# A change to a kernel

A Trainium2 kernel in Tile for eight cores. Each change is traced through the code before it is run; then its result is given, and at the end why.

## The inputs

From the reference program:

~~~python
kernel_name = 'mk_prb_d1_jaxref_r4_92fa31'
~~~

The reference program's inputs, by name, type and shape, before any split over the cores:

~~~text
L0_attn_x: bfloat16 [2, 1024, 512]
L0_attn_Wq: bfloat16 [512, 512]
L0_attn_Wk: bfloat16 [512, 512]
L0_attn_Wv: bfloat16 [512, 512]
L0_attn_Wo: bfloat16 [512, 512]
L0_ffn_router_weight: bfloat16 [8, 512]
L0_ffn_e_score_correction_bias: bfloat16 [8]
L0_ffn_gate_w: bfloat16 [8, 352, 512]
L0_ffn_up_w: bfloat16 [8, 352, 512]
L0_ffn_down_w: bfloat16 [8, 512, 352]
L0_ffn_shared_gate_w: bfloat16 [704, 512]
L0_ffn_shared_up_w: bfloat16 [704, 512]
L0_ffn_shared_down_w: bfloat16 [512, 704]
~~~

## The kernel

This version passes the check below.

~~~python
import concourse.bass as bass
from concourse import masks, mybir
BF = mybir.dt.bfloat16
F32 = mybir.dt.float32
ALU = mybir.AluOpType
ACTF = mybir.ActivationFunctionType
AX = mybir.AxisListType
GROUPS = [list(range(8))]
T = 1024
NT = 8
D = 512
KB = 4
E = 8
IE = 88
IS = 176
FH = E * IE + IS
NF = 7
HD = 32
def input_shard_spec():
    q = ("core_b", "hbm")
    return {
        "L0_attn_x": ("core_a", None, None),
        "L0_attn_Wq": (q, None),
        "L0_attn_Wk": (q, None),
        "L0_attn_Wv": (q, None),
        "L0_attn_Wo": (None, q),
        "L0_ffn_gate_w": (None, q, None),
        "L0_ffn_up_w": (None, q, None),
        "L0_ffn_down_w": (None, None, q),
        "L0_ffn_shared_gate_w": (q, None),
        "L0_ffn_shared_up_w": (q, None),
        "L0_ffn_shared_down_w": (None, q),
    }
def frows(t):
    return min(128, FH - 128 * t)
def kernel(tc, ins, outs):
    nc = tc.nc
    out = outs[0]
    x = ins["L0_attn_x"][0]
    cwD = nc.dram_tensor("cw_bounce", [E, T], BF)
    from contextlib import ExitStack
    with ExitStack() as st:
        cst = st.enter_context(tc.sbuf_pool(name="cst", bufs=1))
        big = st.enter_context(tc.sbuf_pool(name="big", bufs=1))
        wk = st.enter_context(tc.sbuf_pool(name="wk", bufs=3))
        pp = st.enter_context(tc.sbuf_pool(name="pp", bufs=4))
        ps = st.enter_context(tc.psum_pool(name="ps", bufs=1))
        def mm(shape, dt=F32, name="mm"):
            return ps.tile(shape, dt, name=name, tag="mm", bufs=4)
        def sp(shape, name="sp"):
            return ps.tile(shape, F32, name=name, tag="sp", bufs=2)
        xs = big.tile([128, NT, D], BF, name="xs")
        xv = x.rearrange("(t p) f -> p t f", p=128)
        for i in range(4):
            nc.sync.dma_start(out=xs[:, 2 * i:2 * i + 2, :], in_=xv[:, 2 * i:2 * i + 2, :])
        wT = big.tile([128, 3, KB, 128], BF, name="wT")
        for i, n in enumerate(("Wq", "Wk", "Wv")):
            nc.sync.dma_start_transpose(out=wT[:, i], in_=ins["L0_attn_" + n][:, :])
        seed = cst.tile([128, 1], F32, name="seed")
        nc.vector.memset(seed[:], 0.0)
        nc.scalar.activation(seed[:], seed[:], ACTF.Silu)
        rw = cst.tile([E, D], BF, name="rw")
        nc.scalar.dma_start(out=rw[:], in_=ins["L0_ffn_router_weight"][:, :])
        bias_b = cst.tile([128, E], BF, name="bias_b")
        nc.scalar.dma_start(out=bias_b[:], in_=ins["L0_ffn_e_score_correction_bias"][:].partition_broadcast(128))
        guT = big.tile([128, 2, KB, FH], BF, name="guT")
        for c0 in (0, E * IE // 2):
            for i, name in enumerate(("gate_w", "up_w")):
                flat = ins["L0_ffn_" + name][:, :, :].rearrange("e i d -> (e i) d")
                c1 = c0 + E * IE // 2
                nc.sync.dma_start_transpose(out=guT[:, i, :, c0:c1], in_=flat[c0:c1, :])
        for i, name in enumerate(("gate_w", "up_w")):
            nc.sync.dma_start_transpose(out=guT[:, i, :, E * IE:FH], in_=ins["L0_ffn_shared_" + name][:, :])
        woT = big.tile([128, D], BF, name="woT")
        nc.sync.dma_start_transpose(out=woT[:].unsqueeze(1), in_=ins["L0_attn_Wo"][:, :])
        dn = big.tile([128, KB, 128 * NF], BF, name="dn")
        dT = big.tile([128, NF, D], BF, name="dT")
        dw = ins["L0_ffn_down_w"]
        nc.gpsimd.memset(dn[:, :, FH:128 * NF], 0.0)
        for b in range(KB):
            nc.sync.dma_start(
                out=dn[:, b, 0:E * IE].rearrange("p (e j) -> p e j", e=E),
                in_=dw[:, 128 * b:128 * b + 128, :].rearrange("e p j -> p e j"))
        nc.sync.dma_start(out=dn[:, :, E * IE:FH],
                          in_=ins["L0_ffn_shared_down_w"][:, :].rearrange("(b p) f -> p b f", p=128))
        for b in range(KB):
            nc.sync.dma_start_transpose(out=dT[:, :, 128 * b:128 * b + 128], in_=dn[:, b, :])
        ident = cst.tile([128, 128], BF, name="ident")
        masks.make_identity(nc, ident[:])
        mhalf = cst.tile([128, NT], F32, name="mhalf")
        nc.gpsimd.memset(mhalf[:], -0.5)
        ident4 = cst.tile([128, 128], BF, name="ident4")
        nc.gpsimd.tensor_scalar(out=ident4[:], in0=ident[:], scalar1=0.25, scalar2=None, op0=ALU.mult)
        ones = cst.tile([128, 32], BF, name="ones")
        nc.vector.memset(ones[:], 1.0)
        neg1 = cst.tile([128, 128], BF, name="neg1")
        nc.vector.memset(neg1[:], -1.0)
        mA = cst.tile([128, 4, 128], BF, name="mA")
        mB = cst.tile([128, 32], BF, name="mB")
        tA = cst.tile([128, 4, 128], BF, name="tA")
        tB = cst.tile([128, 32], BF, name="tB")
        i32 = cst.tile([128, 32], BF, name="i32")
        def build_masks():
            for tl in (mA, tA):
                nc.gpsimd.memset(tl[:].rearrange("p a b -> p (a b)").bitcast(F32), 0.0)
            nc.gpsimd.memset(mB[:], -30000.0)
            nc.gpsimd.memset(tB[:], -30000.0)
            for g in range(4):
                r = slice(32 * g, 32 * g + 32)
                nc.gpsimd.affine_select(out=mB[r, :], in_=mB[r, :], pattern=[[1, 32]], compare_op=ALU.is_ge,
                                        fill=0.0, base=0, channel_multiplier=-1)
                nc.gpsimd.affine_select(out=tB[r, :], in_=tB[r, :], pattern=[[-1, 32]], compare_op=ALU.is_ge,
                                        fill=0.0, base=0, channel_multiplier=1)
            with nc.allow_low_precision("sums of a one and zeros"):
                nc.vector.tensor_reduce(out=i32[:], in_=ident[:].rearrange("p (g c) -> p c g", g=4), axis=AX.X,
                                        op=ALU.add)
            for b in range(4):
                nc.vector.tensor_copy(mA[:, b, 32 * b:32 * b + 31], i32[:, 1:32])
                nc.vector.tensor_copy(tA[:, b, 32 * b + 1:32 * b + 32], i32[:, 0:31])
                if b > 0:
                    nc.vector.tensor_copy(mA[:, b, 0:32 * b], i32[:, 0:1].broadcast_to([128, 32 * b]))
                if b < 3:
                    nc.vector.tensor_copy(tA[:, b, 32 * b + 32:128], i32[:, 31:32].broadcast_to([128, 96 - 32 * b]))
        qT = big.tile([128, T], BF, name="qT")
        kT = big.tile([128, T], BF, name="kT")
        vS = big.tile([128, NT, 128], BF, name="vS")
        mx = big.tile([128, NT, 128], BF, name="mx")
        mT = big.tile([128, T], BF, name="mT")
        order = tc.manual_schedule(engines={mybir.EngineType.PE})
        st.enter_context(order)
        rwT = cst.tile([128, KB, E], BF, name="rwT")
        def warm(n):
            pt = mm([128, 128], F32, "warm")
            for i in range(n):
                nc.tensor.matmul(pt[:], lhsT=ident[:], rhs=ident[:], start=True, stop=True)
        def router_weights():
            pt = mm([128, KB, E], BF, "pt")
            for k in range(KB):
                nc.tensor.transpose(pt[:, k, :], rw[:, 128 * k:128 * k + 128], ident[0:E, 0:E])
            nc.scalar.copy(rwT[:], pt[:])
        xnT = big.tile([128, KB, T], BF, name="xnT")
        mv = cst.tile([128, NT, 2], F32, name="mv")
        rstd = cst.tile([128, NT], F32, name="rstd")
        lg = mm([128, NT, E], F32, "lg")
        stt = cst.tile([128, NT, 6], F32, name="stt")
        xn = big.tile([128, NT, D], BF, name="xn")
        nmn = cst.tile([128, NT], F32, name="nmn")
        junk = [cst.tile([128, D], BF, name=f"junk{i}") for i in range(2)]
        RD = D ** -0.5
        def stats(t):
            nc.vector.bn_stats(stt[:, t, :], xs[:, t, :])
            nc.vector.bn_aggr(mv[:, t, :], stt[:, t, :])
        def stats_act(t):
            nc.scalar.activation(junk[0][:], xs[:, t, :], ACTF.Identity, scale=-RD / D, accum_out=nmn[:, t:t + 1])
            nc.scalar.activation(junk[1][:], xs[:, t, :], ACTF.Square, scale=RD, bias=nmn[:, t:t + 1],
                                 accum_out=mv[:, t, 1:2])
        def mean_act(t):
            nc.gpsimd.tensor_scalar(out=mv[:, t, 0:1], in0=nmn[:, t:t + 1], scalar1=-1.0 / RD, scalar2=None,
                                    op0=ALU.mult)
        def ln_rstd(a, b):
            ts = slice(a, b)
            nc.gpsimd.tensor_scalar(out=rstd[:, ts], in0=mv[:, ts, 1], scalar1=1e-5, scalar2=None, op0=ALU.add)
            nc.gpsimd.tensor_tensor(rstd[:, ts], rstd[:, ts], mhalf[:, ts], ALU.pow)
        def norm(t):
            nc.vector.tensor_scalar(out=xn[:, t, :], in0=xs[:, t, :], scalar1=mv[:, t, 0:1], scalar2=rstd[:, t:t + 1],
                                    op0=ALU.subtract, op1=ALU.mult)
        def xn_trans(t, evac=nc.scalar.copy):
            pt = mm([128, KB, 128], BF, "pt")
            for k in range(KB):
                nc.tensor.transpose(pt[:, k, :], xn[:, t, 128 * k:128 * k + 128], ident[:])
            evac(xnT[:, :, 128 * t:128 * t + 128], pt[:])
        part_qk = [sp([128, 2, 512], "qk") for _ in range(2)]
        part_v = {}
        def proj_qk(j):
            n, c = j // 2, 256 * (j % 2)
            for i in range(2):
                for k in range(KB):
                    nc.tensor.matmul(part_qk[i][:, n, c:c + 256], lhsT=wT[:, i, k, :],
                                     rhs=xnT[:, k, 256 * j:256 * j + 256], start=(k == 0), stop=(k == KB - 1))
        def evac_q(n):
            nc.scalar.mul(qT[:, 512 * n:512 * n + 512], part_qk[0][:, n, :], HD ** -0.5)
        def evac_k(n):
            nc.vector.tensor_copy(kT[:, 512 * n:512 * n + 512], part_qk[1][:, n, :])
        def proj_v(j, evac=nc.scalar.copy):
            n = j // 2
            if j % 2 == 0:
                part_v[n] = mm([128, 4, 128], F32, "vp")
            vp = part_v[n]
            for t in (2 * j, 2 * j + 1):
                for k in range(KB):
                    nc.tensor.matmul(vp[:, t % 4, :], lhsT=xnT[:, k, 128 * t:128 * t + 128],
                                     rhs=wT[:, 2, k, :], start=(k == 0), stop=(k == KB - 1))
            if j % 2:
                evac(vS[:, 4 * n:4 * n + 4, :], vp[:])
        def router(t):
            for k in range(KB):
                nc.tensor.matmul(lg[:, t, :], lhsT=xnT[:, k, 128 * t:128 * t + 128], rhs=rwT[:, k, :],
                                 start=(k == 0), stop=(k == KB - 1))
        gtie = cst.tile([128, NT, 4], F32, name="gtie")
        etie = cst.tile([128, NT, E], F32, name="etie")
        ezer = cst.tile([128, NT, E], F32, name="ezer")
        CWB = big.tile([128, NF - 1, T], BF, name="CWB")
        def tie_breaks():
            nc.gpsimd.iota(etie[:], pattern=[[0, NT], [1, E]], base=0, channel_multiplier=0,
                           allow_small_or_imprecise_dtypes=True)
            nc.gpsimd.tensor_scalar(out=gtie[:], in0=etie[:, :, 0:4], scalar1=-2.0 ** -22, scalar2=None, op0=ALU.mult)
            nc.gpsimd.tensor_scalar(out=ezer[:], in0=etie[:], scalar1=-1e-30, scalar2=None, op0=ALU.mult)
            nc.gpsimd.tensor_scalar(out=etie[:], in0=etie[:], scalar1=-2.0 ** -22, scalar2=1.0, op0=ALU.mult, op1=ALU.add)
            nc.gpsimd.memset(CWB[64:128, 5, :].bitcast(F32), 1.001937866210938)
        pend = {}
        def row_max(qt, chunks=(0, 1)):
            w = 128 * (qt + 1)
            qs = slice(128 * qt, 128 * qt + 128)
            for ci in chunks:
                c = 512 * ci
                if c >= w:
                    continue
                wc = min(512, w - c)
                diag = c + wc == w
                s = [sp([128, 2, 512], "smax") for _ in range(2)]
                for h in range(4):
                    r = slice(32 * h, 32 * h + 32)
                    nc.tensor.matmul(s[h // 2][:, h % 2, 0:wc], lhsT=qT[r, qs], rhs=kT[r, c:c + wc],
                                     start=True, stop=not diag, tile_position=(32 * h, 0))
                if diag:
                    for b in range(4):
                        for h in range(4):
                            r = slice(32 * h, 32 * h + 32)
                            o = wc - 128 + 32 * b
                            nc.tensor.matmul(s[h // 2][:, h % 2, o:o + 32], lhsT=mA[r, b, :], rhs=mB[r, :],
                                             start=False, stop=b == 3, tile_position=(32 * h, 0))
                if w <= 512:
                    dst = [mx[:, qt, 0:64:32], mx[:, qt, 64:128:32]]
                else:
                    m = wk.tile([128, 4], F32, name="mpart", bufs=4)
                    pend.setdefault(qt, []).append(m)
                    dst = [m[:, 0:2], m[:, 2:4]]
                for a in range(2):
                    nc.vector.tensor_reduce(out=dst[a], in_=s[a][:, :, 0:wc], axis=AX.X, op=ALU.max)
                if len(pend.get(qt, ())) == 2:
                    nc.vector.tensor_tensor(mx[:, qt, 0:128:32], pend[qt][0][:], pend[qt][1][:], ALU.max)
        def max_rows(q0, q1):
            pt = mm([128, 2, 128], BF, "ptm")
            for i, qt in enumerate((q0, q1)):
                nc.tensor.transpose(pt[:, i, :], mx[:, qt, :], ident[:])
            nc.vector.tensor_copy(mT[:, 128 * q0:128 * q1 + 128], pt[:].rearrange("p a b -> p (a b)"))
        ET = mybir.EngineType
        with tc.manual_schedule(engines={ET.PE, ET.DVE, ET.Activation, ET.Pool}):
            build_masks()
            nc.gpsimd.memset(mx[:].rearrange("p a b -> p (a b)").bitcast(F32), 0.0)
            warm(44)
            for t in (1, 3):
                stats_act(t)
            stats(0)
            ln_rstd(0, 1)
            stats(2)
            mean_act(1)
            ln_rstd(1, 3)
            stats(4)
            norm(0)
            norm(1)
            norm(2)
            mean_act(3)
            ln_rstd(3, 5)
            stats(5)
            ln_rstd(5, 6)
            norm(3)
            stats(7)
            norm(4)
            stats(6)
            ln_rstd(6, 8)
            norm(5)
            xn_trans(0)
            warm(4)
            xn_trans(1)
            warm(4)
            xn_trans(2)
            proj_qk(0)
            xn_trans(3)
            router_weights()
            proj_v(0)
            proj_qk(1)
            xn_trans(4)
            norm(6)
            norm(7)
            proj_v(1)
            xn_trans(5)
            evac_q(0)
            for t in range(4):
                router(t)
            xn_trans(6, nc.vector.tensor_copy)
            evac_k(0)
            proj_qk(2)
            xn_trans(7)
            proj_v(2)
            for t in range(4, NT):
                router(t)
            proj_qk(3)
            evac_q(1)
            evac_k(1)
            proj_v(3)
            tie_breaks()
        R3 = [128, NT, E]
        score = cst.tile(R3, F32, name="score")
        nc.scalar.activation(score[:], lg[:], ACTF.Tanh, scale=0.5)
        nc.vector.tensor_scalar(out=score[:], in0=score[:], scalar1=0.5, scalar2=0.5, op0=ALU.mult, op1=ALU.add)
        sfc = cst.tile(R3, F32, name="sfc")
        nc.vector.tensor_tensor(sfc[:], score[:], bias_b[:].unsqueeze(1).broadcast_to(R3), ALU.add)
        sft = cst.tile(R3, F32, name="sft")
        nc.vector.tensor_tensor(sft[:], sfc[:], etie[:], ALU.mult)
        def top2(v, n, nm):
            sh = [128, NT, n]
            m1 = wk.tile([128, NT], F32, name=nm + "m1")
            nc.vector.tensor_reduce(out=m1[:], in_=v[:], axis=AX.X, op=ALU.max)
            o1 = wk.tile(sh, F32, name=nm + "o1")
            nc.vector.tensor_tensor(o1[:], v[:], m1[:].unsqueeze(2).broadcast_to(sh), ALU.is_equal)
            nc.vector.scalar_tensor_tensor(out=o1[:], in0=o1[:], scalar=-3e38, in1=v[:], op0=ALU.mult, op1=ALU.add)
            m2 = wk.tile([128, NT], F32, name=nm + "m2")
            nc.vector.tensor_reduce(out=m2[:], in_=o1[:], axis=AX.X, op=ALU.max)
            sl = wk.tile(sh, F32, name=nm + "s")
            nc.vector.tensor_tensor(sl[:], v[:], m2[:].unsqueeze(2).broadcast_to(sh), ALU.is_ge)
            return sl
        gsum = cst.tile([128, NT, 4], F32, name="gsum")
        sv = sfc[:].rearrange("p t (g s) -> p t g s", s=2)
        nc.vector.tensor_tensor(gsum[:], sv[:, :, :, 0], sv[:, :, :, 1], ALU.add)
        gab = cst.tile([128, NT, 4], F32, name="gab")
        nc.vector.scalar_tensor_tensor(out=gab[:], in0=gsum[:], scalar=-1.0, in1=gsum[:], op0=ALU.mult, op1=ALU.max)
        nc.vector.tensor_tensor(gab[:], gab[:], gtie[:], ALU.mult)
        nc.vector.tensor_tensor(gsum[:], gsum[:], gab[:], ALU.add)
        gsel = top2(gsum, 4, "g")
        msk = cst.tile(R3, F32, name="msk")
        nc.vector.tensor_tensor(msk[:].rearrange("p t (g s) -> p t g s", s=2),
                                sft[:].rearrange("p t (g s) -> p t g s", s=2),
                                gsel[:].unsqueeze(3).broadcast_to([128, NT, 4, 2]), ALU.mult)
        nc.vector.tensor_tensor(msk[:], msk[:], ezer[:], ALU.add)
        esel = top2(msk, E, "e")
        wsel = cst.tile(R3, F32, name="wsel")
        nc.vector.tensor_tensor(wsel[:], score[:], esel[:], ALU.mult)
        wsum = cst.tile([128, NT], F32, name="wsum")
        nc.vector.tensor_reduce(out=wsum[:], in_=wsel[:], axis=AX.X, op=ALU.add)
        nc.vector.tensor_scalar(out=wsum[:], in0=wsum[:], scalar1=1e-20, scalar2=None, op0=ALU.add)
        wrec = cst.tile([128, NT], F32, name="wrec")
        nc.vector.reciprocal(wrec[:], wsum[:])
        cw = cst.tile([128, E, NT], BF, name="cw")
        nc.vector.scalar_tensor_tensor(out=cw[:].rearrange("p e t -> p t e"), in0=wsel[:], scalar=2.5,
                                       in1=wrec[:].unsqueeze(2).broadcast_to(R3), op0=ALU.mult, op1=ALU.mult)
        def spread_weights():
            pt = mm([64, 128], BF, "ptc")
            nc.tensor.transpose(pt[:], cw[:].rearrange("p e t -> p (e t)"), ident[:])
            cwT = cst.tile([64, 128], BF, name="cwT")
            nc.vector.tensor_copy(cwT[:], pt[:])
            nc.sync.dma_start(out=cwD.rearrange("e (t p) -> (e t) p", p=128), in_=cwT[:])
            for t in range(NF - 1):
                f = 128 * t
                while f < min(128 * t + 128, E * IE):
                    e = f // IE
                    f2 = min((e + 1) * IE, 128 * t + 128)
                    nc.sync.dma_start(out=CWB[f - 128 * t:f2 - 128 * t, t, :],
                                      in_=cwD[e:e + 1, :].broadcast_to([f2 - f, T]))
                    f = f2
        hT = big.tile([128, NF, T], BF, name="hT")
        def ffn_up(t, n, pool):
            r = frows(t)
            cs = slice(512 * n, 512 * n + 512)
            gu = []
            for i in range(2):
                g = mm([128, 512], F32, "gu")
                for k in range(KB):
                    nc.tensor.matmul(g[0:r, :], lhsT=guT[:, i, k, 128 * t:128 * t + r], rhs=xnT[:, k, cs],
                                     start=(k == 0), stop=(k == KB - 1))
                gu.append(g)
            a = wk.tile([128, 512], BF, name="sil", bufs=4)
            nc.scalar.activation(a[0:r, :], gu[0][0:r, :], ACTF.Silu)
            if pool:
                b = wk.tile([128, 512], BF, name="ub", bufs=3)
                nc.scalar.copy(b[:], gu[1][:])
                nc.gpsimd.tensor_tensor(hT[:, t, cs], a[:], b[:], ALU.mult)
            else:
                nc.vector.tensor_tensor(hT[0:r, t, cs], a[0:r, :], gu[1][0:r, :], ALU.mult)
        chunks = [(0, 0), (1, 0), (2, 0), (3, 0), (4, 0), (4, 1), (5, 0), (5, 1), (6, 0), (6, 1), (7, 0), (7, 1)]
        extra = {3: spread_weights, 6: lambda: max_rows(0, 1), 7: lambda: max_rows(2, 3), 10: lambda: max_rows(4, 5),
                 13: lambda: max_rows(6, 7)}
        up = [(t, n) for n in range(2) for t in range(NF)]
        unweighted = []
        for i, (t, n) in enumerate(up):
            ffn_up(t, n, i in (0, 1, 2, 4, 8, 10, 11))
            if t < NF - 1:
                unweighted.append((t, slice(512 * n, 512 * n + 512)))
            if i < len(chunks):
                row_max(chunks[i][0], (chunks[i][1],))
            if i in extra:
                extra[i]()
            if i >= 3:
                for tw, cs in unweighted:
                    nc.gpsimd.tensor_tensor(hT[:, tw, cs], hT[:, tw, cs], CWB[:, tw, cs], ALU.mult)
                unweighted = []
        pTs, pOs, oTs = {}, {}, {}
        def scores_t(blk, jp):
            q0 = 256 * blk
            pT = pTs[blk, jp] = pp.tile([128, 4, 512], BF, name="pT", bufs=4)
            diag = jp == blk
            s = [sp([128, 2, 512], "sT") for _ in range(2)]
            rows = [slice(32 * h, 32 * h + 32) for h in range(4)]
            kj = [slice(256 * jp, 256 * jp + 128), slice(256 * jp + 128, 256 * jp + 256)]
            def o(h, a, b):
                return s[h // 2][:, h % 2, a:b]
            for h in range(4):
                m = mT[32 * h:32 * h + 1, q0:q0 + 256]
                if diag:
                    rhs = m.rearrange("p (a b) -> p a b", a=2).unsqueeze(2).broadcast_to([1, 2, 2, 128])
                    dst = s[h // 2][:, h % 2, :].rearrange("p (a c b) -> p a c b", a=2, c=2)
                else:
                    rhs = m.unsqueeze(1).broadcast_to([1, 2, 256])
                    dst = s[h // 2][:, h % 2, :].rearrange("p (a b) -> p a b", a=2)
                nc.tensor.matmul(dst, lhsT=neg1[32 * h:32 * h + 1, :], rhs=rhs, start=True, stop=False,
                                 tile_position=(32 * h, 0))
            c0 = 128 if diag else 0
            for h in range(4):
                nc.tensor.matmul(o(h, c0, c0 + 256), lhsT=kT[rows[h], kj[0]], rhs=qT[rows[h], q0:q0 + 256],
                                 start=False, stop=False, tile_position=(32 * h, 0))
            for h in range(4):
                nc.tensor.matmul(o(h, c0 + 256, 512), lhsT=kT[rows[h], kj[1]], rhs=qT[rows[h], q0 + c0:q0 + 256],
                                 start=False, stop=not diag, tile_position=(32 * h, 0))
            if diag:
                for off in (128, 384):
                    for b in range(4):
                        for h in range(4):
                            c = off + 32 * b
                            nc.tensor.matmul(o(h, c, c + 32), lhsT=tA[rows[h], b, :], rhs=tB[rows[h], :],
                                             start=False, stop=off == 384 and b == 3, tile_position=(32 * h, 0))
            for a in range(2):
                nc.scalar.activation(pT[:, 2 * a:2 * a + 2, c0:512], s[a][:, :, c0:512], ACTF.Exp)
        open_y, done, ready, ychs = {}, [], set(), {}
        YS = 288
        def down_gen():
            for tt in range(NT):
                if tt < NT - 1:
                    y = mm([128, D], F32, "y")
                    parts = [(y[:], slice(0, D))]
                else:
                    y = [sp([128, 2, 512], "y") for _ in range(2)]
                    parts = [(y[0][:, 0, 0:YS], slice(0, YS)), (y[1][:, 0, 0:D - YS], slice(YS, D))]
                open_y[tt] = parts
                for t in range(NF):
                    r = frows(t)
                    for o, cs in parts:
                        nc.tensor.matmul(o, lhsT=hT[0:r, t, 128 * tt:128 * tt + 128], rhs=dT[0:r, t, cs],
                                         start=(t == 0), stop=False)
                    if t == NF - 1 and tt < NT - 2:
                        done.append(tt)
                    yield
                if tt >= NT - 2:
                    for o, cs in parts:
                        nc.tensor.matmul(o, lhsT=ident4[:], rhs=xs[:, tt, cs], start=False, stop=False)
                    yield
        downs = down_gen()
        def project(tt):
            blk, half = tt // 2, tt % 2
            if half == 0:
                ychs[blk] = wk.tile([128, 2, D], BF, name="ych", bufs=2)
            (y, _), = open_y.pop(tt)
            nc.tensor.matmul(y, lhsT=oTs[blk][:, 128 * half:128 * half + 128], rhs=woT[:], start=False, stop=True)
            nc.vector.scalar_tensor_tensor(out=ychs[blk][:, half, :], in0=xs[:, tt, :], scalar=0.25, in1=y,
                                           op0=ALU.mult, op1=ALU.add)
            if half == 1:
                scatter(blk)
                todo.append((reduce, blk))
        def fill(n):
            for _ in range(n):
                if done and done[0] // 2 in ready:
                    project(done.pop(0))
                elif len(done) < 2:
                    next(downs, None)
        def pv(blk, jp):
            pT = pTs[blk, jp]
            if jp == 0:
                pOs[blk] = [mm([128, 256], F32, "po") for _ in range(2)]
            nj = 2 * blk + 2
            for den in (1, 0):
                for j in (2 * jp, 2 * jp + 1):
                    a = 128 if j == nj - 1 else 0
                    c = 256 * (j % 2) + (128 if jp == blk else 0)
                    for h in range(4):
                        nc.tensor.matmul(pOs[blk][den][32 * h:32 * h + 32, a:256],
                                         lhsT=ones[:] if den else vS[:, j, 32 * h:32 * h + 32],
                                         rhs=pT[:, h, c:c + 256 - a],
                                         start=(j == 0), stop=(j == nj - 1), tile_position=(0, 32 * h))
            if jp == blk:
                rc = wk.tile([128, 256], F32, name="rc", bufs=2)
                oT = oTs[blk] = wk.tile([128, 256], BF, name="oT", bufs=2)
                halves = [slice(128 * half, 128 * half + 128) for half in range(2)]
                for group in [halves] if blk < 3 else [[hs] for hs in halves]:
                    for hs in group:
                        nc.vector.reciprocal(rc[:, hs], pOs[blk][1][:, hs])
                    for hs in group:
                        nc.vector.tensor_tensor(oT[:, hs], pOs[blk][0][:, hs], rc[:, hs], ALU.mult)
        recvs, fins = {}, {}
        for blk in range(3):
            recvs[blk] = big.tile([128, 8, 2, 64], BF, name=f"recv{blk}")
            fins[blk] = big.tile([128, 2, 2, 8, 64], BF, name=f"fin{blk}")
        for half in range(2):
            recvs['l', half] = big.tile([128, 8, 64], BF, name=f"recvl{half}")
            fins['l', half] = big.tile([128, 2, 8, 64], BF, name=f"finl{half}")
        def send(i, dst, src, **pattern):
            inc = cc.remote_dma_broadcast_einops(dst[:], src[:], remote_sem=cc.sems[i], **pattern)
            cc.wait_inc(cc.sems[i], inc, acquire=[dst[:]])
        def scatter(blk):
            send(2 * blk, recvs[blk], ychs[blk], rearrange="R p t (S f) -> S p R t f")
        def reduce(blk):
            red = wk.tile([128, 2, 2, 64], BF, name="red", bufs=2)
            rv = recvs[blk][:].rearrange("p (b r) t f -> p b r t f", b=2)
            t2 = wk.tile([128, 2, 2, 2, 64], F32, name="t2", bufs=2)
            eng = nc.vector if blk == 2 else nc.gpsimd
            eng.tensor_tensor(t2[:], rv[:, :, 0:2], rv[:, :, 2:4], ALU.add)
            eng.tensor_tensor(red[:], t2[:, :, 0], t2[:, :, 1], ALU.add)
            send(2 * blk + 1, fins[blk], red, repeat="R p b t f -> S p b t R f")
        def store(blk):
            for b in range(2):
                nc.sync.dma_start(
                    out=out[b, 256 * blk:256 * blk + 256].rearrange("(t p) f -> p t f", p=128),
                    in_=fins[blk][:, b].rearrange("p t r f -> p t (r f)"))
        def last_project(half):
            tt = NT - 2 + half
            ych = ychs[tt, 'l'] = wk.tile([128, D], BF, name="ychl", bufs=2)
            for i, (y, cs) in enumerate(open_y[tt]):
                nc.tensor.matmul(y, lhsT=oTs[3][:, 128 * half:128 * half + 128], rhs=woT[:, cs], start=False, stop=True)
                if half == 0 or i == 1:
                    nc.scalar.copy(ych[:, cs], y)
                else:
                    nc.vector.tensor_copy(ych[:, cs], y)
        def last_scatter(half):
            send(6 + half, recvs['l', half], ychs[NT - 2 + half, 'l'], rearrange="R p (S f) -> S p R f")
        def last_gather(half):
            red = wk.tile([128, 2, 64], BF, name="redl", bufs=2)
            rv = recvs['l', half][:].rearrange("p (b r) f -> p b r f", b=2)
            t2 = wk.tile([128, 2, 2, 64], F32, name="t2l", bufs=2)
            nc.vector.tensor_tensor(t2[:], rv[:, :, 0:2], rv[:, :, 2:4], ALU.add)
            nc.vector.tensor_tensor(red[:], t2[:, :, 0], t2[:, :, 1], ALU.add)
            send(8 + half, fins['l', half], red, repeat="R p b f -> S p b R f")
        def last_store(half):
            r0 = T - 256 + 128 * half
            (nc.sync, nc.scalar)[half].dma_start(
                out=out[:, r0:r0 + 128].rearrange("b p f -> p b f"),
                in_=fins['l', half][:].rearrange("p b r f -> p b (r f)"))
        st.enter_context(tc.manual_schedule(engines={mybir.EngineType.PE, mybir.EngineType.DVE}))
        cc = st.enter_context(tc.collective(
            replica_groups=GROUPS, sems=10, shared_outs=[b[:] for b in [*recvs.values(), *fins.values()]]))
        rounds = [(b, j) for b in range(4) for j in range(b + 1)]
        ydown = [8, 4, 8, 6, 6, 5, 7, 6, 3, 3, 8]
        todo = []
        for i in range(len(rounds) + 1):
            now, todo = todo, []
            if i < len(rounds):
                scores_t(*rounds[i])
            n = ydown[i]
            if i > 0:
                blk, jp = rounds[i - 1]
                if jp == 0 and blk > 0:
                    ready.add(blk - 1)
                    fill(2)
                    n -= 2
                pv(blk, jp)
            if i == len(rounds):
                fill(n - 4)
                last_project(0)
                last_scatter(0)
                n = 4
            fill(n)
            for f, blk in now:
                f(blk)
                if f is reduce:
                    todo.append((store, blk))
        last_project(1)
        last_scatter(1)
        for f in (last_gather, last_store):
            for half in range(2):
                f(half)
        for f, blk in todo:
            f(blk)
~~~

## The check

Each version is built for the chip and then run in the instruction-level simulator with its race detector on. The run must end, and the outputs must be finite and agree with the reference within bounds. A version can fail by a data race, a semaphore race, a deadlock, NaN or inf, wrong values, a read of memory that it has not written, or a refusal by the build. The simulator fills memory that was never written with NaN and refuses most reads of bytes that still belong to an earlier tile. Tile gives a tile its slot at its first write; tiles of one tag take their slots in the order in which the code first writes them, while other ready work may be reordered; a deadlock over slots is found when the kernel is built.

## Change 1, to the kernel above

~~~diff
--- before.py
+++ after.py
@@ -126,7 +126,7 @@
         vS = big.tile([128, NT, 128], BF, name="vS")
         mx = big.tile([128, NT, 128], BF, name="mx")
         mT = big.tile([128, T], BF, name="mT")
-        order = tc.manual_schedule(engines={mybir.EngineType.PE})
+        order = tc.manual_schedule(engines={mybir.EngineType.PE, mybir.EngineType.Pool})
         st.enter_context(order)
         rwT = cst.tile([128, KB, E], BF, name="rwT")
         def warm(n):
@@ -348,7 +348,7 @@
             pt = mm([64, 128], BF, "ptc")
             nc.tensor.transpose(pt[:], cw[:].rearrange("p e t -> p (e t)"), ident[:])
             cwT = cst.tile([64, 128], BF, name="cwT")
-            nc.vector.tensor_copy(cwT[:], pt[:])
+            nc.scalar.copy(cwT[:], pt[:])
             nc.sync.dma_start(out=cwD.rearrange("e (t p) -> (e t) p", p=128), in_=cwT[:])
             for t in range(NF - 1):
                 f = 128 * t
@@ -369,31 +369,32 @@
                     nc.tensor.matmul(g[0:r, :], lhsT=guT[:, i, k, 128 * t:128 * t + r], rhs=xnT[:, k, cs],
                                      start=(k == 0), stop=(k == KB - 1))
                 gu.append(g)
-            a = wk.tile([128, 512], BF, name="sil", bufs=4)
+            a = wk.tile([128, 512], BF, name="sil", bufs=6)
             nc.scalar.activation(a[0:r, :], gu[0][0:r, :], ACTF.Silu)
             if pool:
-                b = wk.tile([128, 512], BF, name="ub", bufs=3)
-                nc.scalar.copy(b[:], gu[1][:])
-                nc.gpsimd.tensor_tensor(hT[:, t, cs], a[:], b[:], ALU.mult)
+                b = wk.tile([128, 512], BF, name="ub", bufs=6)
+                nc.scalar.copy(b[0:r, :], gu[1][0:r, :])
+                nc.gpsimd.tensor_tensor(hT[0:r, t, cs], a[0:r, :], b[0:r, :], ALU.mult)
             else:
                 nc.vector.tensor_tensor(hT[0:r, t, cs], a[0:r, :], gu[1][0:r, :], ALU.mult)
         chunks = [(0, 0), (1, 0), (2, 0), (3, 0), (4, 0), (4, 1), (5, 0), (5, 1), (6, 0), (6, 1), (7, 0), (7, 1)]
-        extra = {3: spread_weights, 6: lambda: max_rows(0, 1), 7: lambda: max_rows(2, 3), 10: lambda: max_rows(4, 5),
+        extra = {2: spread_weights, 6: lambda: max_rows(0, 1), 7: lambda: max_rows(2, 3), 10: lambda: max_rows(4, 5),
                  13: lambda: max_rows(6, 7)}
         up = [(t, n) for n in range(2) for t in range(NF)]
         unweighted = []
         for i, (t, n) in enumerate(up):
-            ffn_up(t, n, i in (0, 1, 2, 4, 8, 10, 11))
+            if i in extra:
+                extra[i]()
+            ffn_up(t, n, i in (0, 1, 2, 3, 4, 5, 6, 8, 10))
             if t < NF - 1:
                 unweighted.append((t, slice(512 * n, 512 * n + 512)))
             if i < len(chunks):
                 row_max(chunks[i][0], (chunks[i][1],))
-            if i in extra:
-                extra[i]()
-            if i >= 3:
-                for tw, cs in unweighted:
-                    nc.gpsimd.tensor_tensor(hT[:, tw, cs], hT[:, tw, cs], CWB[:, tw, cs], ALU.mult)
-                unweighted = []
+            for tw, cs in unweighted[:2 if i > 6 else 1] if i > 4 else []:
+                nc.gpsimd.tensor_tensor(hT[:, tw, cs], hT[:, tw, cs], CWB[:, tw, cs], ALU.mult)
+                unweighted.remove((tw, cs))
+        for tw, cs in unweighted:
+            nc.gpsimd.tensor_tensor(hT[:, tw, cs], hT[:, tw, cs], CWB[:, tw, cs], ALU.mult)
         pTs, pOs, oTs = {}, {}, {}
         def scores_t(blk, jp):
             q0 = 256 * blk
~~~

### Trace

1. The diff, hunk by hunk.
 - (a) `order` covers {PE, Pool} instead of {PE}.
 - (b) The `cwT` evacuation moves from `nc.vector.tensor_copy` to `nc.scalar.copy` (reads PSUM tag "mm", writes SBUF).
 - (c) "sil" goes from 4 to 6 bufs and "ub" from 3 to 6. The pool branch is cut to partitions `0:r`.
 - (d) `spread_weights` moves from key 3 to key 2.
 - (e) `extra[i]()` runs before `ffn_up`. The pool set becomes (0,1,2,3,4,5,6,8,10).
 - (f) CWB multiplies on `hT` are drained one or two per trip from i=5, with a final loop for the rest.

2. Hunk (c), shapes. FH = 8·88+176 = 880, so `frows(6)` = 880−768 = 112, and the other t give 128. The pool set now holds i=6, which is (t=6, n=0). The matmul writes `g[0:r, :]`, Silu writes `a[0:r, :]`, the copy reads `gu[1][0:r, :]` and writes `b[0:r, :]`, and the Pool product reads both on 0:112. Would the old full-height form have read unwritten rows 112..127? It would, but the new slices stop at r. `down_gen` reads `hT[0:r, t, ...]`, again 112 rows. No unwritten byte is read.

3. Operand legality. The Pool product takes `hT`, `a` and `b`, all SBUF bf16, so the Trainium skill's PSUM page, which bars GpSimd from PSUM, is respected: ACT brings `gu[1]` into `b` first. In (b) ScalarE reads a bf16 PSUM tile [64,128] and writes SBUF bf16. The same page allows any read dtype at element alignment, and its 4-byte rule concerns PSUM writes, which this copy does not make.

4. Space. Each "sil" or "ub" buffer is 512·2 = 1024 bytes a partition, so growth is 5 KiB. The large pool: xs 8192, wT 3072, guT 14080, woT 1024, dn 7168, dT 7168, five 2048-byte tiles 10240, xnT 8192, xn 8192, CWB 12288, hT 14336, recv 6144+2048, fin 12288+4096. The sum is 118528 bytes. pT adds 16384, and the wk and cst tiles add a few tens of KiB. The total lies well under the roughly 208 KiB usable. PSUM stays 4·2 KiB + 2·4 KiB.

5. Hunk (f), run by hand. Pairs are appended at t<6.
 - i=0..4: nothing is drained.
 - i=5: the list is (0..5, n0); `[:1]` drains (0,0).
 - i=6: t=6 is not appended; (1,0) drains.
 - i=7: (0,1) is appended; (2,0),(3,0) drain.
 - i=8: (1,1) is appended; (4,0),(5,0) drain.
 - i=9: (2,1) is appended; (0,1),(1,1) drain.
 - i=10: (3,1) is appended; (2,1),(3,1) drain.
 - i=11: (4,1) drains. i=12: (5,1) drains. i=13: the list is empty.
 
 The slice `[:k]` is a copy, so `remove` during iteration skips nothing, and tuples of an int and a slice compare equal. All 12 pairs are weighted once, and the tail loop runs zero trips.

6. Does any weighting precede its product? (2,1) is written by DVE at i=9 (not in the pool set) and weighted at i=10. (4,1) is written by DVE at i=11 earlier in the same trip. (3,1) is a Pool product in trip 10 ahead of the multiply. Each is a read of `hT` bytes written earlier in code, so Tile adds the dependence. Same-engine Pool pairs use the same partitions.

7. CWB before the first multiply. The first reader is at i=5; `spread_weights` runs at i=2, writing rows by DMA from `cwD`. For t=5, f runs 640..704, giving CWB rows 0..63; rows 64..127 come from `tie_breaks`, where the fp32 pattern of 1.00193787 is a pair of bf16 ones. Every row has a writer earlier in code.

8. Hunks (d), (e): sources ready in code order? `cw` is complete before the loop. `max_rows(0,1)` at i=6 needs `row_max` of trips 0,1; `max_rows(2,3)` at i=7 needs trips 2,3. At i=10, qt 4 and 5 come from chunks 4..7. At i=13, qt 6 and 7 come from chunks 8..11, the last in trip 11. All earlier, so `mx` holds real maxima.

9. Deadlock at the "mm" slots. First writes: gu0, gu0, gu1, gu1, ptc, gu2, gu2. With four slots, ptc takes gu0's first after Silu of trip 0, which needs only a "sil" slot. The ptc transpose waits on `cw`, made by DVE from the ACT Tanh and from Pool tie values. Does anything in that chain wait on PE past ptc? `score` reads `lg`, finished by `router(7)`; `etie`, `gtie` and `ezer` come from `tie_breaks`, ahead of the loop on Pool. DVE reduces for `row_max` of trips 0,1 free the "sp" slots. The gu2 slots wait on ACT and Pool work of earlier trips only.

10. Deadlock through ordered Pool. Pool's queue is products 0..5, CWB (0,0), product 6, CWB (1,0), CWB (2,0),(3,0), product 8, and so on. Suppose Pool stands at CWB (0,0) waiting for the DMA. Products 0..5 are done, so their "sil" and "ub" slots return. The DMA depends on `cwT`, copied by ACT from ptc, whose PE place is before gu2, and ACT is not under manual order in this section. Could ACT wait on a "ub" slot while the `cwT` copy lies behind? Before ptc only trips 0 and 1 fill two of six slots, and even gu of trips 2..5 fits in six without Pool moving. The wait ends.

11. The later context names {PE, DVE}, inside {PE, Pool}. Whether Pool stays ordered there is not printed. If ordered, `reduce(blk)` runs after `scatter(blk)` in code, and each core sends before the wait its peers meet. PE and DVE need no Pool result other than `hT` there, except blk 2 and the two last gathers, whose reduces are on DVE. Under either reading no cycle shows. The wait and increment lines of `cc` are untouched.

12. Numbers. Trips 3, 5, 6 now round the up branch to bf16 before the product, as trips 0, 1, 2, 4 already did; trip 11 loses that rounding. The shift is of bf16 rounding size on a few blocks.

13. Weighing. No certain fault was found. The riskiest new access is the Pool product at t=6 on `hT[0:r]`, closed by the `0:r` slices on `a` and `b`. The residual risk is a slot cycle from ordering Pool, which step 10 closes through six buffers and ptc placed ahead of gu2. The forecast is that the version passes.

Verdict before the run: it passes the check (chance of passing: 88 in 100).

### Result

The version passed the check.

## Why change 1 passed

A near version read memory that it had not written, or went out of bounds:

~~~text
concourse.bass_interp.WorkerFailure: Worker process crashed during simulation: 1 (exit code 1), 2 (exit code 1), 3 (exit code 1), 4 (exit code 1), 5 (exit code 1), 6 (exit code 1), 7 (exit code 1), 8 (exit code 1)
Worker 1 raised RuntimeError: Attempt to read data for psum tensor gu_765 (id: 45) accessed memory that's potentially conflicting with
- gu_714 (line 49, id: 39)
(The other workers' errors are in this exception's `raised`, and on stderr.)
~~~

From that version to this one:

~~~diff
--- before.py
+++ after.py
@@ -374,6 +374,6 @@
             if pool:
                 b = wk.tile([128, 512], BF, name="ub", bufs=6)
-                nc.scalar.copy(b[:], gu[1][:])
-                nc.gpsimd.tensor_tensor(hT[:, t, cs], a[:], b[:], ALU.mult)
+                nc.scalar.copy(b[0:r, :], gu[1][0:r, :])
+                nc.gpsimd.tensor_tensor(hT[0:r, t, cs], a[0:r, :], b[0:r, :], ALU.mult)
             else:
                 nc.vector.tensor_tensor(hT[0:r, t, cs], a[0:r, :], gu[1][0:r, :], ALU.mult)
~~~

The easiest place to break is trip i=6. `up[6]` is `(6, 0)`, and `frows(6)` is min(128, 880 − 768) = 112. The change puts 6 into the pool set, so the t=6 tile takes the pool branch for the first time.

The matmul writes only `g[0:r, :]` and Silu only `a[0:r, :]`, which leaves rows 112 to 127 of `gu[1]` unwritten under that tile's name. `nc.scalar.copy(b[0:r, :], gu[1][0:r, :])` and the product on `0:r` stay inside the written rows. `down_gen` reads `hT[0:r, t, ...]`, so it needs no more.

The near version differs only in those two lines: it reads `gu[1][:]` and `a[:]`. Its message says a read of PSUM tensor `gu_765` touched memory conflicting with `gu_714`. The message names neither trip nor rows, but for every other t `r` is 128 and the two forms are the same, so the refused PSUM read is the full-height copy at t=6, meeting the slot's earlier `gu` tile.

In the first kernel the same full-height lines were safe because its pool set (0,1,2,4,8,10,11) avoids 6 and 13, the only t=6 trips.

The deciding rule, that most reads of bytes still belonging to an earlier tile are refused, comes from the stated check and the message. On a chip the extra rows would likely go unused, since only `0:r` is read later; not run.

The trace in hindsight. The forecast was right, and step 2 decided it: r = 112, and slices that stop there. The near run confirms its claim that the full-height form reads unwritten rows.

Step 9 is false in "wait on ACT and Pool work": the earlier `gu` tiles of trips 0 and 1 are read by ACT alone, and with six "ub" buffers those copies need no Pool progress.

Step 11 is false in "need no Pool result other than `hT`": PE also reads `ident4` and `tB`, which Pool builds earlier, so no cycle follows. That step rightly leaves open how nested manual schedules combine, which is not printed.

The sums in step 4 and the drain order in step 5 recount correctly. The pass settles the doubts on build-time slot deadlock and on accuracy in the simulator.

To carry over. When a change widens the set of loop trips that take a branch, check the short last tile: the reads in that branch should stay within the rows written under that tile's name, by its producer or by a fill.
